# A change to a kernel

A Trainium2 kernel in raw Bass. Each change is traced through the code before it is run; then its result is given, and at the end why.

## The inputs

From the reference program:

~~~python
kernel_name = 'mk_lm_tower_d1_tok_ids256_r4_e57e85'
~~~

The reference program's inputs, by name, type and shape:

~~~text
x: int32 [32, 128]
fside_BS_continuous_positions: float32 [32, 128]
L0_tok_emb: float32 [64, 64]
L0_tok_locality_shapes: float32 [64, 4]
L0_tok_w1: float32 [128, 64, 7]
L0_tok_b1: float32 [128]
L0_tok_w2: float32 [64, 128, 5]
L0_tok_b2: float32 [64]
L0_tok_w3: float32 [1, 64, 3]
L0_tok_b3: float32 [1]
L0_tok_multiscale_widths: float32 [4]
L0_tok_scale_weights: float32 [4]
L0_attn_Wq: float32 [64, 512]
L0_attn_bq: float32 [512]
L0_attn_Wk: float32 [64, 512]
L0_attn_bk: float32 [512]
L0_attn_Wv: float32 [64, 512]
L0_attn_bv: float32 [512]
L0_attn_Wo: float32 [512, 64]
L0_attn_bo: float32 [64]
L0_ffn_Wq_pk: float32 [64, 512]
L0_ffn_pk_keys: float32 [2, 64, 8, 32]
L0_ffn_Wq: float32 [64, 512]
L0_ffn_keys_table: float32 [32768, 64]
L0_ffn_values_table: float32 [32768, 64]
L0_ffn_Wo: float32 [512, 64]
~~~

## The kernel

This version passes the check below. Parts that the changes do not touch are left out, as marked.

~~~python
import math
from contextlib import ExitStack
import numpy as np
import concourse.bass as bass
from concourse import mybir
F32 = mybir.dt.float32
F16 = mybir.dt.float16
I32 = mybir.dt.int32
U32 = mybir.dt.uint32
ALU = mybir.AluOpType
ACT = mybir.ActivationFunctionType
AX_X = mybir.AxisListType.X
B, S, D = 32, 128, 64
VOCAB = 64
C1, C2 = 128, 64
K1, K2, K3 = 7, 5, 3
NSC = 4
H = 8
LAT = 512
NK, DK = 64, 32
TOP = 16
ROWS = NK * NK
HM = 2
HG = H - HM
TG = 128 // TOP
NT = S // TG
QB = 32 // TG
NG = 8
BLOCKS = NT // NG
NV = ROWS // 128
PV = 4
PARTS = NV // PV
PBUF = 4
EARLY = ((), (0, 1, 2, 3), (4, 5), ())
LATE = (6, 7)
KVW = 2 * D
PHI = (1.0 + math.sqrt(5.0)) / 2.0
PHI_INV = float(np.float32(1.0 / PHI))
PHI_INT = 1618.0
TTT_SCALE = PHI_INT / 8.0
SIN_C = PHI * math.sqrt(2.0) * 51.85
COS_C = math.pi / PHI
ROUND = 12582912.0
TWO_PI = 6.283185
LN_EPS = 1e-5
LOWEST = -3.4e38
MASKED = -3.0e38
PAIRS_OF = [TOP // (a + 1) for a in range(TOP)]
NCAND = sum(PAIRS_OF)
NPICK = -(-NCAND // 4) * 4
HALF_ROWS = float(ROWS // 2)
LAST_RUNS = PAIRS_OF.index(1)
CONSTS = {}
# ... lines 54 to 59 left out
NCONST = _at
def score_slot(h):
    return 4 * (h % 2) + h // 2
def shape_constants():
    c = np.zeros((128, NCONST), np.float32)
    p = np.arange(128)
    def put(name, value):
        a, b = CONSTS[name]
        c[:, a:b] = value
# ... lines 69 to 75 left out
    put("rowno", np.where(own_token, np.tile(np.arange(NV), TG)[None, :], -1))
# ... lines 77 to 82 left out
def build(nc, d):
    ctx = ExitStack()
    with ctx:
        def sb(name, shape, dt=F32):
            return ctx.enter_context(nc.sbuf_tensor(name, shape, dt))
        def sem(name):
            return ctx.enter_context(nc.semaphore(name))
# ... lines 90 to 113 left out
        def const(name, parts=128):
            a, b = CONSTS[name]
            return cst[0:parts, a:b]
        ident = const("ident")
# ... lines 118 to 155 left out
        attn_t = sb("attn_t", [128, H, S])
# ... lines 157 to 175 left out
        number16 = sb("number16", [128, NPICK], F16)
# ... lines 177 to 190 left out
        kv = sb("kv", [128, H, KVW])
        f_kt = wide[0:D, 3, :, :]
# ... lines 193 to 199 left out
        ps = [ctx.enter_context(nc.psum_tensor(f"bank{i}", [128, 512], F32)) for i in range(2)]
        ps_a, ps_b = ps
        ps_s = ctx.enter_context(nc.psum_tensor("scores", [128, H, S], F32))
        ps_t = ctx.enter_context(nc.psum_tensor("turned", [128, H, S], F32))
        ps_kv = ctx.enter_context(nc.psum_tensor("kvsum", [128, H, KVW], F32))
# ... lines 205 to 232 left out
        qkv_done, q_copied, k_copied, v_copied = (
            sem("qkv_done"), sem("q_copied"), sem("k_copied"), sem("v_copied"))
        scores_done, abs_done, scores_used, shifted, exp_done = (
            sem("scores_done"), sem("abs_done"), sem("scores_used"), sem("shifted"), sem("exp_done"))
        prob_set, damp_turn, damp_exp, damp_cos, damp_sin, damped = (
            sem("prob_set"), sem("damp_turn"), sem("damp_exp"), sem("damp_cos"), sem("damp_sin"), sem("damped"))
        turned_done, turned_copied = sem("turned_done"), sem("turned_copied")
# ... lines 240 to 245 left out
        rows_ready, rows_spread = sem("rows_ready"), sem("rows_spread")
        rows_taken = sem("rows_taken")
        landed = [sem(f"landed{g}") for g in range(NG)]
        wmask_set, hot_set, sides_found = sem("wmask_set"), sem("hot_set"), sem("sides_found")
        filled, w_copied = sem("filled"), sem("w_copied")
        last_done, last_copied = sem("last_done"), sem("last_copied")
        table_in = [sem(f"table_in{n}") for n in range(PBUF)]
        table_used = sem("table_used")
        group_used = [sem(f"group_used{g}") for g in range(NG)]
        kept = sem("kept")
        kv_copied = sem("kv_copied")
        fq_done, fq_copied, fk_done, fk_copied = (
            sem("fq_done"), sem("fq_copied"), sem("fk_done"), sem("fk_copied"))
        fsim_done, fsim_used, fshifted, fexp_done, fprob_set = (
            sem("fsim_done"), sem("fsim_used"), sem("fshifted"), sem("fexp_done"), sem("fprob_set"))
# ... lines 261 to 264 left out
        class Steps:
            def __init__(self, eng, own):
                self.eng, self.own, self.n = eng, own, 0
            def finish(self):
                self.settle()
                self.eng.sem_clear(self.own)
                self.n = 0
            def step(self, ins):
                ins.then_inc(self.own, 1)
                self.n += 1
            def settle(self):
                self.eng.wait_ge(self.own, self.n)
            def link(self, ins):
                self.step(ins)
                self.settle()
        weight_loads = [
            (cst[:, :], d["consts"][:, :]), (row_base[:, :], d["row_base"][:, :]),
# ... lines 282 to 296 left out
        N_FIRST = 12
        N_LOADS = 16 * (len(weight_loads) - N_FIRST + len(key_loads))
        def fill_bank(n):
            at = 4 * (n % 2)
            return ps_s[:, at:at + 4, :].rearrange("p a b -> p (a b)")
        block = ctx.enter_context(nc.Block())
        def b_is(b, n):
            return isinstance(b, int) and b == n
        def stages(b):
            return {"search": b < B, "field": b < B - 1, "combine": 1 <= b <= B, "rear": 2 <= b <= B + 1}
        FULL = {"search": True, "field": True, "combine": True, "rear": True}
        LOOP = (2, B - 1)
        def run_slots(eng, slot, loop_end=LOOP[1]):
            for b in range(LOOP[0]):
                slot(b, **stages(b))
            with eng.Fori(LOOP[0], loop_end) as b:
                slot(b, **FULL)
            for b in range(loop_end, B + 2):
                slot(b, **stages(b))
        @block.sync
        def _(sp):
            def load(b):
                sp.dma_start(ids[:, :], d["ids"][bass.ds(b * S, S)].partition_broadcast(VOCAB)).then_inc(ids_in, 16)
                sp.dma_start(pos[:, :], d["pos"][bass.ds(b * S, S)].partition_broadcast(128)).then_inc(pos_in, 16)
            def load_part(n):
                head, part = divmod(n, PARTS)
                table = d["table"][(HG + head) * ROWS:(HG + head + 1) * ROWS, :]
                sp.dma_start(last_table[:, n % PBUF, :, :],
                             table.rearrange("(q v) n -> q v n", v=NV)[:, part * PV:(part + 1) * PV, :]
                             ).then_inc(table_in[n % PBUF], 16)
            def slot(b, search, field, combine, rear):
                if field and not b_is(b, B - 2):
                    sp.wait_ge(onehot_set, b + 2)
                    sp.wait_ge(z_set, b + 2)
                    load(b + 2)
                if combine:
                    for part in range(HM * PARTS):
                        if part >= PBUF or not b_is(b, 1):
                            sp.wait_ge(table_used, HM * PARTS * (b - 1) + part - PBUF + 1)
                        load_part(part)
                if rear:
                    sp.wait_ge(out_set, b - 1)
                    sp.dma_start(d["out"][bass.ds((b - 2) * S, S), :], out_sb[:, :]).then_inc(stored, 16)
# ... lines 340 to 353 left out
        def _(pool):
            own = Steps(pool, pool_step)
            def gather(b, odd, first=False):
                live = rows_live[:, odd, :, :]
                pool.wait_ge(rows_ready, b + 1)
                own.link(pool.tensor_tensor(live, rows_t[:, :, 0:HG],
                                             row_base[:, :].unsqueeze(1).to_broadcast([128, NT, HG]), ALU.add))
                pool.sem_inc(rows_taken, 1)
                for g in range(NG):
                    own.settle()
                    if not first:
                        pool.wait_ge(group_used[g], b)
                    for block in range(g * BLOCKS, (g + 1) * BLOCKS):
                        for h in range(HG):
                            pool.indirect_dma_start(
                                gat[:, block * HG + h, :], None, d["table"][:, :],
                                bass.IndirectOffsetOnAxis(rows_live[:, odd, block, h:h + 1], 0)
                            ).then_inc(landed[g], 16)
# ... lines 372 to 380 left out
        def _(act):
            own = Steps(act, act_step)
            A = nc.scalar.activation
            def gates_and_convolutions(b):
                act.wait_ge(conv1_sum, b + 1)
                A(conv1[:, K2 // 2:K2 // 2 + S], ps_conv1, ACT.Gelu, bias=b1[:, 0:1]).then_inc(conv1_act, 1)
                act.wait_ge(conv2_sum, b + 1)
                A(conv2[:, K3 // 2:K3 // 2 + S], ps_conv2, ACT.Gelu, bias=b2[:, 0:1]).then_inc(conv2_act, 1)
                act.wait_ge(conv3_sum, b + 1)
                A(ECTX, ps_conv3, ACT.Exp, scale=-1.0, bias=neg_b3[:, 0:1]).then_inc(gate_exp, 1)
            def wave_of(b):
                act.wait_ge(turn_set, b + 1)
                A(wave[:, :, :], turn[:, :, :], ACT.Sin, scale=TWO_PI).then_inc(wave_done, 1)
            def gauss_of(b):
                act.wait_ge(looked_up, b + 1)
                own.step(A(EAMP, looked[:, D + 2:D + 3], ACT.Exp, scale=-1.0))
                act.wait_ge(z_set, b + 1)
                own.link(A(gauss[:, :, :], z[:, :, :], ACT.Square))
                A(gauss[:, :, :], gauss[:, :, :], ACT.Exp, scale=-0.5).then_inc(gauss_done, 1)
            def deviation(b, n):
                act.wait_ge(var_set, 2 * b + n + 1)
                A(SD, VAR, ACT.Sqrt, scale=1.0 / D, bias=const("lneps")).then_inc(sd_done, 1)
            def keep_projections(b):
                act.wait_ge(qkv_done, b + 1)
                A(qt[:, :, :], ps_q, ACT.Copy).then_inc(q_copied, 1)
                A(kt[:, :, :], ps_k, ACT.Copy).then_inc(k_copied, 1)
                A(vt[:, :], ps_v, ACT.Copy).then_inc(v_copied, 1)
            def keep_scores(b):
                act.wait_ge(scores_done, b + 1)
                A(big_a[:, :, :], ps_s[:, :, :], ACT.Abs, scale=TTT_SCALE).then_inc(abs_done, 1)
            def keep_sums(r):
                act.wait_ge(group_used[NG - 1], r + 1)
                A(kv[:, 0:HG, :], ps_kv[:, 0:HG, :], ACT.Copy).then_inc(kv_copied, 1)
            def keep_w(b, m):
                if m > 0:
                    act.wait_ge(last_done, HM * b + m)
                for n in range(NT // 2):
                    act.wait_ge(filled, NT // 2 * (HM * b + m) + n + 1)
                    A(wide_w[:, :, n * 2 * TG:(n + 1) * 2 * TG].rearrange("p v t -> p t v"),
                      fill_bank(n).rearrange("p (t v) -> p t v", v=NV), ACT.Copy).then_inc(w_copied, 1)
            def keep_last(b):
                act.wait_ge(last_done, HM * (b + 1))
                A(kv[:, HG:H, :], ps_last, ACT.Copy).then_inc(last_copied, 1)
            def slot(b, search, field, combine, rear):
                r = b - 2
                if field:
                    gates_and_convolutions(b + 1)
                if search:
                    act.wait_ge(shifted, b + 1)
                    A(big_a[:, :, :], big_d[:, :, :], ACT.Exp).then_inc(exp_done, 1)
                if search:
                    act.wait_ge(prob_set, b + 1)
                    own.link(A(big_c[:, :, :], big_a[:, :, :], ACT.Square))
                    A(big_c[:, :, :], big_c[:, :, :], ACT.Exp, scale=-1.0 / PHI).then_inc(damp_exp, 1)
                    act.wait_ge(damp_turn, b + 1)
                    A(big_b[:, :, :], big_b[:, :, :], ACT.Sin, scale=TWO_PI).then_inc(damp_sin, 1)
                    A(big_d[:, :, :], big_a[:, :, :], ACT.Sin, scale=-COS_C, bias=const("halfpi")).then_inc(damp_cos, 1)
                if rear:
                    keep_sums(r)
                    act.wait_ge(fk_done, r + 1)
                    if search:
                        act.wait_ge(damp_turn, b + 1)
                    A(f_kt, ps_t[0:D, :, :], ACT.Copy).then_inc(fk_copied, 1)
                if search:
                    act.wait_ge(turned_done, b + 1)
                    A(attn_t[:, :, :], ps_t[:, :, :], ACT.Copy).then_inc(turned_copied, 1)
                    act.wait_ge(ctx_done, b + 1)
                    A(ctx_t[:, :, :], ps_ctx, ACT.Copy).then_inc(ctx_copied, 1)
                if field:
                    wave_of(b + 1)
                if search:
                    deviation(b, 1)
                    act.wait_ge(pkq_done, b + 1)
                    A(ctx_t[:, :, :], ps_ctx, ACT.Copy).then_inc(pkq_copied, 1)
                if rear:
                    act.wait_ge(fshifted, r + 1)
                    A(f_b[:, :, :], f_a[:, :, :], ACT.Exp).then_inc(fexp_done, 1)
                if field:
                    gauss_of(b + 1)
                if rear:
                    act.wait_ge(fturned_done, r + 1)
                    A(f_t[:, :, :], ps_t[:, :, :], ACT.Copy).then_inc(fturned_copied, 1)
                    act.wait_ge(fctx_done, r + 1)
                    A(f_ctx[:, :, :], ps_ctx, ACT.Copy).then_inc(fctx_copied, 1)
                if combine:
                    keep_w(b - 1, 0)
                if field and not b_is(b, 0):
                    deviation(b + 1, 0)
                if search:
                    act.wait_ge(best_found, b + 1)
                    A(picks, best_nof[:, :, :].unsqueeze(3).to_broadcast([128, H, TOP, NPICK]),
                      ACT.Copy).then_inc(best_spread, 1)
                    act.wait_ge(best_shifted, b + 1)
                    A(weight[:, :, :], weight[:, :, :], ACT.Exp).then_inc(best_exp, 1)
                if combine:
                    keep_w(b - 1, 1)
                if b_is(b, 0):
                    deviation(b + 1, 0)
                if field:
                    keep_projections(b + 1)
                if combine:
                    keep_last(b - 1)
                if field:
                    keep_scores(b + 1)
                if own.n:
                    own.finish()
            for dst, src in weight_loads[1:N_FIRST:2]:
                act.dma_start(dst, src).then_inc(loaded, 16)
            act.wait_ge(loaded, 16 * N_FIRST)
            act.wait_ge(ready, 2)
            gates_and_convolutions(0)
            wave_of(0)
            gauss_of(0)
            deviation(0, 0)
            keep_projections(0)
            keep_scores(0)
# ... lines 497 to 499 left out
        def _(dve):
            own = Steps(dve, dve_step)
            step, settle, link = own.step, own.settle, own.link
            V = nc.vector
            def over_keys(x):
                return x.unsqueeze(2).to_broadcast([128, H, S])
            def normalise(src, n, b):
                link(V.tensor_reduce(SUM, src, AX_X, ALU.add))
                link(V.tensor_scalar(MEAN, SUM, 1.0 / D, None, ALU.mult))
                link(V.tensor_scalar(xc[:, :], src, MEAN, None, ALU.subtract))
                link(V.tensor_tensor(sq[:, :], xc[:, :], xc[:, :], ALU.mult))
                V.tensor_reduce(VAR, sq[:, :], AX_X, ALU.add).then_inc(var_set, 1)
                dve.wait_ge(sd_done, 2 * b + n + 1)
                step(V.reciprocal(RS, SD))
                link(V.tensor_scalar(VAR, VAR, 1.0 / D, LN_EPS, ALU.mult, ALU.add))
                link(V.tensor_scalar(NEWT, RS, RS, VAR, ALU.mult, ALU.mult))
                link(V.tensor_scalar(NEWT, NEWT, -0.5, 1.5, ALU.mult, ALU.add))
                V.tensor_scalar(xn[:, 0:D], xc[:, :], RS, NEWT, ALU.mult, ALU.mult).then_inc(xn_set, 1)
            def best16(groups, values, spare, out, numbers):
                for u in groups:
                    step(V.max(out[:, u, 0:8], values[:, u, :]))
                settle()
                for u in groups:
                    step(V.max_index(numbers[:, u, 0:8], out[:, u, 0:8], values[:, u, :]))
                    step(V.match_replace(spare[:, u, :], out[:, u, 0:8], values[:, u, :], LOWEST))
                settle()
                for u in groups:
                    step(V.max(out[:, u, 8:16], spare[:, u, :]))
                settle()
                for u in groups:
                    step(V.max_index(numbers[:, u, 8:16], out[:, u, 8:16], spare[:, u, :]))
                settle()
            def one_hot(b):
                dve.wait_ge(ids_in, 16 * (b + 1))
                V.tensor_scalar(onehot[:, K1 // 2:K1 // 2 + S], ids[:, :], const("vocab", VOCAB), None,
                                ALU.is_equal).then_inc(onehot_set, 1)
            def field_turns(b):
# ... lines 537 to 543 left out
                step(V.tensor_scalar(PHASE, looked[:, D + 3:D + 4], 0.5, 0.25, ALU.mult, ALU.add))
                settle()
                step(V.reciprocal(rwidth[:, :], width[:, :]))
                dve.wait_ge(pos_in, 16 * (b + 1))
                step(V.tensor_scalar(xd[:, :], pos[:, :], CENTER, None, ALU.subtract))
                settle()
                for s in range(NSC):
                    step(V.tensor_scalar(turn[:, s, :], xd[:, :], rwidth[:, s:s + 1], 16.0, ALU.mult, ALU.min))
                settle()
                V.tensor_scalar(z[:, :, :], turn[:, :, :], -16.0, None, ALU.max).then_inc(z_set, 1)
                dve.wait_ge(z_set, b + 1)
# ... lines 555 to 573 left out
            def first_norm(b):
                dve.wait_ge(field_done, b + 1)
                link(V.tensor_copy(h1[:, :], ps_field))
                normalise(h1[:, :], 0, b)
            def keep_xt(b):
                dve.wait_ge(xt_done, 2 * b + 1)
                V.tensor_copy(xt[0:D, :], ps_xt[0:D, :]).then_inc(xt_copied, 1)
            def floors(b):
                dve.wait_ge(abs_done, b + 1)
                link(V.tensor_copy(big_i[:, :, :], big_a[:, :, :]))
                link(V.tensor_tensor(big_b[:, :, :], big_i[:, :, :], big_a[:, :, :], ALU.is_gt))
                link(V.tensor_tensor(big_c[:, :, :], big_i[:, :, :], big_b[:, :, :], ALU.subtract))
            def lattice_weights(b):
                link(V.tensor_scalar(big_i[:, :, :], big_c[:, :, :], 1.0 / 3.0, 0.25, ALU.mult, ALU.add))
                link(V.scalar_tensor_tensor(big_b[:, :, :], big_i[:, :, :], 3.0, big_c[:, :, :],
                                            ALU.mult, ALU.is_equal))
                link(V.tensor_scalar(big_b[:, :, :], big_b[:, :, :], PHI_INV - 1.0, 1.0, ALU.mult, ALU.add))
                V.scalar_tensor_tensor(big_c[:, :, :], ps_s[:, :, :], 0.125, big_b[:, :, :],
                                       ALU.mult, ALU.mult).then_inc(scores_used, 1)
                dve.wait_ge(scores_used, b + 1)
                link(V.tensor_reduce(hstat[:, 0, :], big_c[:, :, :], AX_X, ALU.max))
                V.tensor_tensor(big_d[:, :, :], big_c[:, :, :], over_keys(hstat[:, 0, :]),
                                ALU.subtract).then_inc(shifted, 1)
                dve.wait_ge(exp_done, b + 1)
                link(V.tensor_reduce(hstat[:, 1, :], big_a[:, :, :], AX_X, ALU.add))
                link(V.reciprocal(hstat[:, 2, :], hstat[:, 1, :]))
                V.tensor_tensor(big_a[:, :, :], big_a[:, :, :], over_keys(hstat[:, 2, :]),
                                ALU.mult).then_inc(prob_set, 1)
                dve.wait_ge(prob_set, b + 1)
                link(V.tensor_scalar(big_b[:, :, :], big_a[:, :, :], SIN_C / (2 * math.pi), None, ALU.mult))
                link(V.tensor_scalar(big_i[:, :, :].bitcast(F32), big_b[:, :, :], ROUND, -ROUND, ALU.add, ALU.add))
                V.tensor_tensor(big_b[:, :, :], big_b[:, :, :], big_i[:, :, :].bitcast(F32),
                                ALU.subtract).then_inc(damp_turn, 1)
            def damp(b):
                dve.wait_ge(damp_exp, b + 1)
                dve.wait_ge(damp_sin, b + 1)
                link(V.tensor_tensor(big_b[:, :, :], big_b[:, :, :], big_c[:, :, :], ALU.mult))
                dve.wait_ge(damp_cos, b + 1)
                link(V.tensor_tensor(big_b[:, :, :], big_b[:, :, :], big_d[:, :, :], ALU.add))
                V.tensor_tensor(big_a[:, :, :], big_a[:, :, :], big_b[:, :, :], ALU.mult).then_inc(damped, 1)
            def second_norm(b):
                dve.wait_ge(out_done, b + 1)
                link(V.tensor_tensor(h2[:, :], h1[:, :], ps_out, ALU.add))
                normalise(h2[:, :], 1, b)
                dve.wait_ge(xt_done, 2 * b + 2)
                V.tensor_copy(xt2[:, :], ps_xt[0:D, :]).then_inc(xt_copied, 1)
            sims = big_b[:, :, :].rearrange("p h s -> p (h s)").rearrange("p (u k) -> p u k", k=NK)
            spare = big_c[:, :, :].rearrange("p h s -> p (h s)").rearrange("p (u k) -> p u k", k=NK)
            def best_of_sides(b):
                dve.wait_ge(sim_done, b + 1)
                V.tensor_copy(big_b[:, :, :], ps_s[:, :, :]).then_inc(sims_copied, 1)
                settle()
                dve.wait_ge(sims_copied, b + 1)
                best16(range(2 * H), sims, spare, top, top_no)
                dve.sem_inc(sides_found, 1)
            def best_pairs(b):
                step(V.tensor_copy(top_nof[:, 0:H, :], top_no[:, 0:H, :]))
                step(V.tensor_scalar(top_nof[:, H:2 * H, :], top_no[:, H:2 * H, :], float(NK), -HALF_ROWS,
                                     ALU.mult, ALU.add))
                settle()
                for src, dst in ((top, cand), (top_nof, cand_row)):
                    at = 0
                    for a in range(LAST_RUNS):
                        n = PAIRS_OF[a]
                        step(V.tensor_tensor(dst[:, :, at:at + n], src[:, H:2 * H, 0:n],
                                             src[:, 0:H, a:a + 1].to_broadcast([128, H, n]), ALU.add))
                        at += n
                    n = TOP - LAST_RUNS
                    step(V.tensor_tensor(dst[:, :, at:at + n], src[:, 0:H, LAST_RUNS:TOP],
                                         src[:, H:2 * H, 0:1].to_broadcast([128, H, n]), ALU.add))
                settle()
                best16(range(H), cand, cand2, best, best_no)
                V.tensor_copy(best_nof[:, :, :], best_no[:, :, :]).then_inc(best_found, 1)
                V.tensor_tensor(weight[:, :, :], best[:, :, :], best[:, :, 0:1].to_broadcast([128, H, TOP]),
                                ALU.subtract).then_inc(best_shifted, 1)
            def spread(src, dst):
                return V.tensor_tensor(dst.rearrange("p (h t r) -> p h t r", h=H, t=TG),
                                       src[:, :, :].unsqueeze(2).to_broadcast([128, H, TG, TOP]),
                                       const("placeof").unsqueeze(1).unsqueeze(3).to_broadcast([128, H, TG, TOP]),
                                       ALU.mult)
            def pick_rows(b):
                flat = picks.rearrange("p h r c -> p (h r) c")
                dve.wait_ge(best_spread, b + 1)
                link(V.tensor_tensor(flat, flat, number16[:, :].unsqueeze(1).to_broadcast([128, H * TOP, NPICK]),
                                     ALU.is_equal))
                link(V.tensor_tensor(picks, picks, cand_row[:, :, :].unsqueeze(2).to_broadcast([128, H, TOP, NPICK]),
                                     ALU.mult))
            def row_numbers(b):
                flat = picks.rearrange("p h r c -> p (h r) c")
                for n in (NPICK // 2, NPICK // 4):
                    link(V.tensor_tensor(flat[:, :, 0:n], flat[:, :, 0:n], flat[:, :, n:2 * n], ALU.add))
                with nc.allow_low_precision("a sum of one number and zeros"):
                    link(V.tensor_reduce(row_no[:, :, :].rearrange("p h r -> p (h r)"), flat[:, :, 0:NPICK // 4],
                                         AX_X, ALU.add))
                spread(row_no, spread_rows).then_inc(rows_spread, 1)
                dve.wait_ge(best_exp, b + 1)
                link(V.tensor_reduce(hstat[:, 0, :], weight[:, :, :], AX_X, ALU.add))
                link(V.reciprocal(hstat[:, 1, :], hstat[:, 0, :]))
                link(V.tensor_tensor(weight[:, :, :], weight[:, :, :],
                                     hstat[:, 1, :].unsqueeze(2).to_broadcast([128, H, TOP]), ALU.mult))
                spread(weight, spread_weight).then_inc(picks_set, 1)
            def hand_over(b):
                dve.wait_ge(picks_turned, b + 1)
                if not b_is(b, 0):
                    dve.wait_ge(rows_taken, b)
                step(V.tensor_copy(weight_t[:, :, :], ps_w.rearrange("p (h g) -> p g h", h=H)))
                V.tensor_scalar(rows_t[:, :, :], ps_no.rearrange("p (h g) -> p g h", h=H), HALF_ROWS, None,
                                ALU.add).then_inc(rows_ready, 1)
            def weight_masks(b):
                dve.wait_ge(rows_ready, b + 1)
                if not b_is(b, 0):
                    dve.wait_ge(group_used[NG - 1], b)
                for w in range(QB):
                    ins = V.tensor_tensor(
                        wmask[:, :, w * TG:(w + 1) * TG].rearrange("p (q w h) t -> p q w h t", w=QB, h=HG)[:, :, w],
                        weight_t[:, :, 0:HG].rearrange("p (q w) h -> p q w h", w=QB)[:, :, w]
                        .unsqueeze(3).to_broadcast([128, NT // QB, HG, TG]),
                        const("tokenof").unsqueeze(1).unsqueeze(1).to_broadcast([128, NT // QB, HG, TG]),
                        ALU.mult)
                    if w < QB - 1:
                        step(ins)
                ins.then_inc(wmask_set, 1)
            def last_factors(b):
                dve.wait_ge(rows_ready, b + 1)
                link(V.tensor_copy(last_row[:, :, :], rows_t[:, :, HG:H]))
                link(V.tensor_scalar(last_q[:, :, :], last_row[:, :, :], 1.0 / NV, -0.5 + 0.5 / NV, ALU.mult, ALU.add))
                link(V.tensor_scalar(last_q[:, :, :], last_q[:, :, :], ROUND, -ROUND, ALU.add, ALU.add))
                link(V.scalar_tensor_tensor(last_v[:, :, :], last_q[:, :, :], -float(NV), last_row[:, :, :],
                                            ALU.mult, ALU.add))
            def hot_factors(m, blocks):
                for g in blocks:
                    step(V.tensor_scalar(hot_q[:, g, :], const("number"), last_q[:, g, m:m + 1],
                                         weight_t[:, g, HG + m:HG + m + 1], ALU.is_equal, ALU.mult))
                    step(V.tensor_scalar(hot_v[:, g, :], const("rowno"), last_v[:, g, m:m + 1], None,
                                         ALU.is_equal))
            def slot(b, search, field, combine, rear):
                r = b - 2
                if field:
                    one_hot(b + 1)
                if rear:
                    step(V.tensor_copy(h2_2[:, :], h2_1[:, :]))
                    step(V.tensor_copy(xt2_2[:, :], xt2_1[:, :]))
                    settle()
                if combine:
                    step(V.tensor_copy(h2_1[:, :], h2[:, :]))
                    step(V.tensor_copy(xt2_1[:, :], xt2[:, :]))
                if rear or combine:
                    settle()
                    dve.sem_inc(kept, 1)
                if search and rear:
                    dve.wait_ge(last_done, HM * (b - 1))
                if search:
                    floors(b)
                if rear and combine:
                    hand_over(b - 1)
                if search:
                    lattice_weights(b)
                if search:
                    damp(b)
                if combine:
                    weight_masks(b - 1)
                if rear:
                    dve.wait_ge(fq_done, r + 1)
                    V.tensor_scalar(f_qt[:, :, :], ps_s[0:D, :, :], 0.125, None, ALU.mult).then_inc(fq_copied, 1)
                if field:
                    field_turns(b + 1)
                if combine:
                    last_factors(b - 1)
                    hot_factors(0, range(NT // 2))
                if search:
                    second_norm(b)
                if rear:
                    dve.wait_ge(fsim_done, r + 1)
                    V.tensor_tensor(f_b[:, :, :], ps_s[:, :, :],
                                    const("causal").unsqueeze(1).to_broadcast([128, H, S]),
                                    ALU.add).then_inc(fsim_used, 1)
                    dve.wait_ge(fsim_used, r + 1)
                    link(V.tensor_reduce(f_stat[:, 0, :], f_b[:, :, :], AX_X, ALU.max))
                    V.tensor_tensor(f_a[:, :, :], f_b[:, :, :], over_keys(f_stat[:, 0, :]),
                                    ALU.subtract).then_inc(fshifted, 1)
                if combine:
                    hot_factors(0, range(NT // 2, NT))
                    settle()
                    dve.sem_inc(hot_set, 1)
                if search:
                    best_of_sides(b)
                if rear:
                    dve.wait_ge(fexp_done, r + 1)
                    link(V.tensor_reduce(f_stat[:, 1, :], f_b[:, :, :], AX_X, ALU.add))
                    link(V.reciprocal(f_stat[:, 2, :], f_stat[:, 1, :]))
                    V.tensor_tensor(f_a[:, :, :], f_b[:, :, :], over_keys(f_stat[:, 2, :]),
                                    ALU.mult).then_inc(fprob_set, 1)
                if field:
                    field_basis(b + 1)
                if search:
                    best_pairs(b)
                if combine:
                    settle()
                    dve.wait_ge(filled, NT // 2 * (HM * (b - 1) + 1))
                    hot_factors(1, range(NT))
                    settle()
                    dve.sem_inc(hot_set, 1)
                if field and not b_is(b, 0):
                    first_norm(b + 1)
                if search:
                    pick_rows(b)
                if field and not b_is(b, 0):
                    keep_xt(b + 1)
                if search:
                    row_numbers(b)
                if b_is(b, 0):
                    hand_over(b)
                    first_norm(b + 1)
                    keep_xt(b + 1)
                if rear:
                    dve.wait_ge(fout_done, r + 1)
                    dve.wait_ge(stored, 16 * (r + 1))
                    V.tensor_tensor(out_sb[:, :], h2_2[:, :], ps_out, ALU.add).then_inc(out_set, 1)
                    settle()
                    dve.wait_ge(out_set, r + 1)
                own.finish()
            step(V.memset(onehot[:, :], 0.0))
            step(V.memset(conv1[:, :], 0.0))
            step(V.memset(conv2[:, :], 0.0))
            step(V.memset(xn[:, :], 0.0))
            step(V.memset(cand_row[:, :, :], 0.0))
            step(V.memset(wmask[:, :, :], 0.0))
            step(V.memset(xt[D:D + 1, :], 1.0))
# ... lines 802 to 804 left out
            step(V.tensor_tensor(scale_w2[:, :], scale_weight[:, :], scale_weight[:, :], ALU.mult))
            step(V.tensor_copy(number16[:, :], const("number")[:, 0:NPICK]))
            step(V.tensor_copy(blockof16[:, :], const("blockof")))
            V.tensor_scalar(neg_b3[:, :], b3[:, :], -1.0, None, ALU.mult).then_inc(ready, 1)
            settle()
            one_hot(0)
            field_turns(0)
# ... lines 812 to 817 left out
        def _(pe):
            mm = nc.tensor.matmul
            turn_ = nc.tensor.transpose
            def fixed_wait_first():
                pe.wait_ge(ready, 2)
            def convolve(b):
                pe.wait_ge(onehot_set, b + 1)
                for k in range(K1):
                    ins = mm(ps_conv1, w1[:, k, :], onehot[:, k:k + S], start=(k == 0), stop=(k == K1 - 1))
                ins.then_inc(conv1_sum, 1)
                mm(ps_look, onehot[:, K1 // 2:K1 // 2 + S], vocab_rows[:, :], start=True,
                   stop=True).then_inc(lookup_done, 1)
                pe.wait_ge(conv1_act, b + 1)
                for k in range(K2):
                    ins = mm(ps_conv2, w2[:, k, :], conv1[:, k:k + S], start=(k == 0), stop=(k == K2 - 1))
                ins.then_inc(conv2_sum, 1)
                pe.wait_ge(conv2_act, b + 1)
                for k in range(K3):
                    ins = mm(ps_conv3, conv2[:, k:k + S], w3[:, k:k + 1], start=(k == 0), stop=(k == K3 - 1))
                ins.then_inc(conv3_sum, 1)
            def field_product(b):
                pe.wait_ge(amps_set, b + 1)
                mm(ps_field, basis[:, :], amps[:, :], start=True, stop=True).then_inc(field_done, 1)
            def turn_first_norm(b):
                pe.wait_ge(xn_set, 2 * b + 1)
                turn_(ps_xt, xn[:, :], ident).then_inc(xt_done, 1)
            def projections(b):
                pe.wait_ge(xt_copied, 2 * b + 1)
                for c in range(4):
                    mm(ps_q[:, c, :], wq[:, 128 * c:128 * (c + 1)], xt[:, :], start=True, stop=True)
                    mm(ps_k[:, c, :], wk[:, 128 * c:128 * (c + 1)], xt[:, :], start=True, stop=True)
                mm(ps_v, xt[:, :], wv[:, :], start=True, stop=True).then_inc(qkv_done, 1)
            def scores(b):
                pe.wait_ge(q_copied, b + 1)
                pe.wait_ge(k_copied, b + 1)
                for h in range(H):
                    at = D * (h % 2)
                    ins = mm(ps_s[:, score_slot(h), :], qt[at:at + D, h // 2, :], kt[at:at + D, h // 2, :],
                             start=True, stop=True)
                ins.then_inc(scores_done, 1)
            def sum_rows(b, groups):
                for g in groups:
                    pe.wait_ge(landed[g], 16 * BLOCKS * HG * (b + 1))
                    for block in range(g * BLOCKS, (g + 1) * BLOCKS):
                        at = block // QB * 32
                        for h in range(HG):
                            n = block * HG + h
                            ins = mm(ps_kv[at:at + 32, h, :], wmask[:, n, :], gat[:, n, :],
                                     start=(block % QB == 0 and h % 4 == 0),
                                     stop=(block % QB == QB - 1 and h in (3, HG - 1)))
                    ins.then_inc(group_used[g], 1)
            def fill_w(b, m):
                pe.wait_ge(hot_set, HM * b + m + 1)
                for n in range(NT // 2):
                    fixed_wait_first()
                    if n >= 2 or m > 0:
                        pe.wait_ge(w_copied, NT // 2 * (HM * b + m) + n - 1)
                    for g in (2 * n, 2 * n + 1):
                        at = g % 2 * TG * NV
                        ins = mm(fill_bank(n)[:, at:at + TG * NV], hot_q[:, g, :], hot_v[:, g, :],
                                 start=True, stop=True)
                    ins.then_inc(filled, 1)
            def multiply_last(b, m):
                fixed_wait_first()
                pe.wait_ge(w_copied, NT // 2 * (HM * b + m + 1))
                for part in range(PARTS):
                    n = m * PARTS + part
                    fixed_wait_first()
                    pe.wait_ge(table_in[n % PBUF], 16 * (HM * PARTS // PBUF * b + n // PBUF + 1))
                    for v in range(part * PV, (part + 1) * PV):
                        ins = mm(ps_last[:, m, :], wide_w[:, v, :], last_table[:, n % PBUF, v % PV, :],
                                 start=(v == 0), stop=(v == NV - 1))
                    ins.then_inc(table_used, 1)
                pe.wait_ge(table_used, HM * PARTS * b + (m + 1) * PARTS)
                pe.sem_inc(last_done, 1)
            def turn_picks(b):
                fixed_wait_first()
                if not b_is(b, 0):
                    pe.wait_ge(last_copied, b)
                for src, dst, block_of, is_set in (
                        (spread_rows, ps_no, blockof16[:, :], rows_spread),
                        (spread_weight, ps_w, const("blockof"), picks_set)):
                    pe.wait_ge(is_set, b + 1)
                    for h in range(H):
                        ins = mm(dst[:, h * NT:(h + 1) * NT], src[:, h * 128:(h + 1) * 128],
                                 block_of, start=True, stop=True)
                ins.then_inc(picks_turned, 1)
            def turn_keys(r, free, n):
                pe.wait_ge(free, n)
                pe.wait_ge(kv_copied, r + 1)
                for h in range(H):
                    ins = turn_(ps_t[:, h, :], kv[:, h, :], ident)
                ins.then_inc(fk_done, 1)
            def table_queries(r):
                pe.wait_ge(kept, r + 2)
                for h in range(H):
                    ins = mm(ps_s[0:D, h, :], f_wq[:, D * h:D * (h + 1)], xt2_2[:, :], start=True, stop=True)
                ins.then_inc(fq_done, 1)
            def slot(b, search, field, combine, rear):
                r = b - 2
                if field:
                    convolve(b + 1)
                if rear and not search:
                    fixed_wait_first()
                    table_queries(r)
                    sum_rows(r, LATE)
                    turn_keys(r, rows_ready, B)
                elif rear:
                    sum_rows(r, LATE)
                    turn_keys(r, v_copied, b + 1)
                    fixed_wait_first()
                    pe.wait_ge(scores_used, b + 1)
                    table_queries(r)
                if rear:
                    pe.wait_ge(fk_copied, r + 1)
                if search:
                    pe.wait_ge(v_copied, b + 1)
                    pe.wait_ge(damped, b + 1)
                    for h in range(H):
                        ins = turn_(ps_t[:, h, :], big_a[:, score_slot(h), :], ident)
                    ins.then_inc(turned_done, 1)
                    pe.wait_ge(turned_copied, b + 1)
                    for h in range(H):
                        at = D * (h % 2)
                        ins = mm(ps_ctx[at:at + D, h // 2, :], vt[:, D * h:D * (h + 1)], attn_t[:, h, :],
                                 start=True, stop=True)
                    ins.then_inc(ctx_done, 1)
                    if field:
                        pe.wait_ge(looked_up, b + 2)
                    pe.wait_ge(ctx_copied, b + 1)
                    for c in range(4):
                        mm(ps_out, ctx_t[:, c, :], wo[:, c, :], start=(c == 0), stop=False)
                    mm(ps_out, ones[:, :], bo[:, :], start=False, stop=True).then_inc(out_done, 1)
                if rear:
                    pe.wait_ge(fq_copied, r + 1)
                    for h in range(H):
                        ins = mm(ps_s[:, h, :], f_qt[:, h, :], f_kt[:, h, :], start=True, stop=True)
                    ins.then_inc(fsim_done, 1)
                if combine:
                    pe.wait_ge(wmask_set, b)
                    sum_rows(b - 1, EARLY[0])
                if search:
                    pe.wait_ge(xn_set, 2 * b + 2)
                    turn_(ps_xt, xn[:, :], ident).then_inc(xt_done, 1)
                    pe.wait_ge(xt_copied, 2 * b + 2)
                    for c in range(4):
                        ins = mm(ps_ctx[:, c, :], f_wpk[:, 128 * c:128 * (c + 1)], xt2[:, :], start=True, stop=True)
                    ins.then_inc(pkq_done, 1)
                    pe.wait_ge(pkq_copied, b + 1)
                    if rear:
                        pe.wait_ge(fsim_used, r + 1)
                    else:
                        pe.wait_ge(scores_used, b + 1)
                    for c in range(4):
                        ins = mm(ps_s[:, 2 * c:2 * c + 2, :].rearrange("p a b -> p (a b)"), ctx_t[:, c, :],
                                 pkbd[:, c, :], start=True, stop=True)
                    ins.then_inc(sim_done, 1)
                if combine:
                    sum_rows(b - 1, EARLY[1])
                if rear:
                    pe.wait_ge(fprob_set, r + 1)
                    for h in range(H):
                        ins = turn_(ps_t[:, h, :], f_a[:, h, :], ident)
                    ins.then_inc(fturned_done, 1)
                    pe.wait_ge(fturned_copied, r + 1)
                    for h in range(H):
                        at = D * (h % 2)
                        ins = mm(ps_ctx[at:at + D, h // 2, :], kv[:, h, D:KVW], f_t[:, h, :], start=True, stop=True)
                    ins.then_inc(fctx_done, 1)
                if combine:
                    if search:
                        pe.wait_ge(sides_found, b + 1)
                    if rear:
                        pe.wait_ge(fsim_used, r + 1)
                    fill_w(b - 1, 0)
                if field:
                    field_product(b + 1)
                if combine:
                    multiply_last(b - 1, 0)
                    fill_w(b - 1, 1)
                if b_is(b, 0):
                    turn_picks(b)
                if field:
                    turn_first_norm(b + 1)
                    fixed_wait_first()
                    pe.wait_ge(sims_copied, b + 1)
                    if combine:
                        pe.wait_ge(w_copied, NT // 2 * HM * b)
                    projections(b + 1)
                if combine:
                    multiply_last(b - 1, 1)
                    sum_rows(b - 1, EARLY[2])
                if field:
                    scores(b + 1)
                if rear:
                    pe.wait_ge(fctx_copied, r + 1)
                    for c in range(4):
                        ins = mm(ps_out, f_ctx[:, c, :], f_wo[:, c, :], start=(c == 0), stop=(c == 3))
                    ins.then_inc(fout_done, 1)
                if combine:
                    sum_rows(b - 1, EARLY[3])
                if search and not b_is(b, 0):
                    turn_picks(b)
            pe.wait_ge(loaded, 16 * N_FIRST)
# ... lines 1022 to 1029 left out
def kernel(**inputs):
# ... lines 1031 to 1059 left out
    for name, value in layout.items():
        value = np.ascontiguousarray(value)
        arrays[f"in_{name}"] = value
        d[name] = nc.dram_tensor(f"in_{name}", value.shape, mybir.dt.from_np(value.dtype), kind="ExternalInput").ap()
    d["out"] = nc.dram_tensor("out", (B * S, D), F32, kind="ExternalOutput").ap()
# ... lines 1065 to 1068 left out
~~~

## The check

Each version is built for the chip and then run in the instruction-level simulator with its race detector on. The run must end, and the outputs must be finite and agree with the reference within bounds. A version can fail by a data race, a semaphore race, a deadlock, NaN or inf, wrong values, a read of memory that it has not written, or a refusal by the build. The simulator fills memory that was never written with NaN and refuses most reads of bytes that still belong to an earlier tile.

## Change 1, to the kernel above

~~~diff
--- before.py
+++ after.py
@@ -408,9 +408,6 @@
             def keep_scores(b):
                 act.wait_ge(scores_done, b + 1)
                 A(big_a[:, :, :], ps_s[:, :, :], ACT.Abs, scale=TTT_SCALE).then_inc(abs_done, 1)
-            def keep_sums(r):
-                act.wait_ge(group_used[NG - 1], r + 1)
-                A(kv[:, 0:HG, :], ps_kv[:, 0:HG, :], ACT.Copy).then_inc(kv_copied, 1)
             def keep_w(b, m):
                 if m > 0:
                     act.wait_ge(last_done, HM * b + m)
@@ -435,15 +432,15 @@
                     act.wait_ge(damp_turn, b + 1)
                     A(big_b[:, :, :], big_b[:, :, :], ACT.Sin, scale=TWO_PI).then_inc(damp_sin, 1)
                     A(big_d[:, :, :], big_a[:, :, :], ACT.Sin, scale=-COS_C, bias=const("halfpi")).then_inc(damp_cos, 1)
-                if rear:
-                    keep_sums(r)
+                if search:
+                    act.wait_ge(turned_done, b + 1)
+                    A(attn_t[:, :, :], ps_t[:, :, :], ACT.Copy).then_inc(turned_copied, 1)
+                if rear:
                     act.wait_ge(fk_done, r + 1)
                     if search:
                         act.wait_ge(damp_turn, b + 1)
-                    A(f_kt, ps_t[0:D, :, :], ACT.Copy).then_inc(fk_copied, 1)
-                if search:
-                    act.wait_ge(turned_done, b + 1)
-                    A(attn_t[:, :, :], ps_t[:, :, :], ACT.Copy).then_inc(turned_copied, 1)
+                    A(f_kt, ps_kv[0:D, :, :], ACT.Copy).then_inc(fk_copied, 1)
+                if search:
                     act.wait_ge(ctx_done, b + 1)
                     A(ctx_t[:, :, :], ps_ctx, ACT.Copy).then_inc(ctx_copied, 1)
                 if field:
@@ -464,18 +461,16 @@
                     A(f_ctx[:, :, :], ps_ctx, ACT.Copy).then_inc(fctx_copied, 1)
                 if combine:
                     keep_w(b - 1, 0)
-                if field and not b_is(b, 0):
-                    deviation(b + 1, 0)
                 if search:
                     act.wait_ge(best_found, b + 1)
                     A(picks, best_nof[:, :, :].unsqueeze(3).to_broadcast([128, H, TOP, NPICK]),
                       ACT.Copy).then_inc(best_spread, 1)
                     act.wait_ge(best_shifted, b + 1)
                     A(weight[:, :, :], weight[:, :, :], ACT.Exp).then_inc(best_exp, 1)
+                if field:
+                    deviation(b + 1, 0)
                 if combine:
                     keep_w(b - 1, 1)
-                if b_is(b, 0):
-                    deviation(b + 1, 0)
                 if field:
                     keep_projections(b + 1)
                 if combine:
@@ -651,11 +646,13 @@
                                        src[:, :, :].unsqueeze(2).to_broadcast([128, H, TG, TOP]),
                                        const("placeof").unsqueeze(1).unsqueeze(3).to_broadcast([128, H, TG, TOP]),
                                        ALU.mult)
-            def pick_rows(b):
+            def find_picks(b):
                 flat = picks.rearrange("p h r c -> p (h r) c")
                 dve.wait_ge(best_spread, b + 1)
-                link(V.tensor_tensor(flat, flat, number16[:, :].unsqueeze(1).to_broadcast([128, H * TOP, NPICK]),
+                step(V.tensor_tensor(flat, flat, number16[:, :].unsqueeze(1).to_broadcast([128, H * TOP, NPICK]),
                                      ALU.is_equal))
+            def pick_rows(b):
+                settle()
                 link(V.tensor_tensor(picks, picks, cand_row[:, :, :].unsqueeze(2).to_broadcast([128, H, TOP, NPICK]),
                                      ALU.mult))
             def row_numbers(b):
@@ -728,6 +725,9 @@
                     hand_over(b - 1)
                 if search:
                     lattice_weights(b)
+                if rear:
+                    dve.wait_ge(group_used[NG - 1], r + 1)
+                    V.tensor_copy(kv[:, 0:HG, :], ps_kv[:, 0:HG, :]).then_inc(kv_copied, 1)
                 if search:
                     damp(b)
                 if combine:
@@ -768,18 +768,20 @@
                 if search:
                     best_pairs(b)
                 if combine:
-                    settle()
-                    dve.wait_ge(filled, NT // 2 * (HM * (b - 1) + 1))
-                    hot_factors(1, range(NT))
+                    for n in range(NT // 2):
+                        settle()
+                        dve.wait_ge(filled, NT // 2 * HM * (b - 1) + n + 1)
+                        hot_factors(1, (2 * n, 2 * n + 1))
                     settle()
                     dve.sem_inc(hot_set, 1)
                 if field and not b_is(b, 0):
                     first_norm(b + 1)
                 if search:
-                    pick_rows(b)
+                    find_picks(b)
                 if field and not b_is(b, 0):
                     keep_xt(b + 1)
                 if search:
+                    pick_rows(b)
                     row_numbers(b)
                 if b_is(b, 0):
                     hand_over(b)
@@ -902,40 +904,38 @@
                         ins = mm(dst[:, h * NT:(h + 1) * NT], src[:, h * 128:(h + 1) * 128],
                                  block_of, start=True, stop=True)
                 ins.then_inc(picks_turned, 1)
-            def turn_keys(r, free, n):
-                pe.wait_ge(free, n)
+            def turn_keys(r):
                 pe.wait_ge(kv_copied, r + 1)
+                pe.wait_ge(last_copied, r + 1)
                 for h in range(H):
-                    ins = turn_(ps_t[:, h, :], kv[:, h, :], ident)
+                    ins = turn_(ps_kv[:, h, :], kv[:, h, :], ident)
                 ins.then_inc(fk_done, 1)
-            def table_queries(r):
-                pe.wait_ge(kept, r + 2)
+            def table_queries(slot_no):
+                pe.wait_ge(kept, slot_no)
                 for h in range(H):
                     ins = mm(ps_s[0:D, h, :], f_wq[:, D * h:D * (h + 1)], xt2_2[:, :], start=True, stop=True)
                 ins.then_inc(fq_done, 1)
             def slot(b, search, field, combine, rear):
                 r = b - 2
+                if search:
+                    pe.wait_ge(v_copied, b + 1)
                 if field:
                     convolve(b + 1)
-                if rear and not search:
+                if rear:
                     fixed_wait_first()
-                    table_queries(r)
+                    if search:
+                        pe.wait_ge(scores_used, b + 1)
+                    table_queries(b)
                     sum_rows(r, LATE)
-                    turn_keys(r, rows_ready, B)
-                elif rear:
-                    sum_rows(r, LATE)
-                    turn_keys(r, v_copied, b + 1)
-                    fixed_wait_first()
-                    pe.wait_ge(scores_used, b + 1)
-                    table_queries(r)
-                if rear:
-                    pe.wait_ge(fk_copied, r + 1)
-                if search:
-                    pe.wait_ge(v_copied, b + 1)
+                if search:
                     pe.wait_ge(damped, b + 1)
                     for h in range(H):
                         ins = turn_(ps_t[:, h, :], big_a[:, score_slot(h), :], ident)
                     ins.then_inc(turned_done, 1)
+                if rear:
+                    fixed_wait_first()
+                    turn_keys(r)
+                if search:
                     pe.wait_ge(turned_copied, b + 1)
                     for h in range(H):
                         at = D * (h % 2)
@@ -950,6 +950,7 @@
                     mm(ps_out, ones[:, :], bo[:, :], start=False, stop=True).then_inc(out_done, 1)
                 if rear:
                     pe.wait_ge(fq_copied, r + 1)
+                    pe.wait_ge(fk_copied, r + 1)
                     for h in range(H):
                         ins = mm(ps_s[:, h, :], f_qt[:, h, :], f_kt[:, h, :], start=True, stop=True)
                     ins.then_inc(fsim_done, 1)
~~~

### Trace

**Step 1, the hunks in order.**
- ACT: `keep_sums` is removed, with its wait on `group_used[NG - 1]`, its read of `ps_kv` and its `kv_copied` increment.
- ACT slot: the `attn_t` copy moves before the `f_kt` copy, and `f_kt` now reads `ps_kv[0:D]` instead of `ps_t[0:D]`.
- ACT slot: `deviation(b + 1, 0)` moves behind the `picks` spread and the weight Exp.
- DVE: `pick_rows` splits into `find_picks` and `pick_rows`, with `keep_xt` between them.
- DVE: a `tensor_copy` of `ps_kv` heads 0..5 into `kv` is added after `lattice_weights`.
- DVE: `hot_factors(1, ...)` becomes eight pairs, each with its own `filled` wait.
- PE: `turn_keys` writes `ps_kv` and waits on `kv_copied` and `last_copied`. `table_queries` takes `b` and comes first. `v_copied` moves to the slot top, and `fk_copied` moves to just before the field similarities.

**Step 2, sizes and operand rules.** `ps_kv` is [128, 8, 128] fp32, 4096 B per partition, two banks, the same shape as `ps_t`. Each head's transpose writes 512 B inside one bank. DVE reads PSUM and writes SBUF with one fp32 input, and ACT reads [64, 8, 128] into `f_kt`. All are legal, and no space is added.

**Step 3, is `kv` complete before the transposes?** At b=2, r=0, heads 0..5 come from the DVE copy, which increments `kv_copied` to 1. Heads 6 and 7 come from `keep_last(0)` in ACT slot 1, giving `last_copied` = 1. PE waits for both at r+1 = 1. At b=17 both thresholds are 16. At b=33 they are 32, and `keep_last(31)` ran in ACT slot 32. Both sources are covered by name.

**Step 4, may DVE read `ps_kv` while PE writes it?** DVE waits for `group_used[7]` at r+1, which rides on the last matmul of group 7. The Trainium skill's tensor engine page states that matmuls complete in program order, so group 6 and all earlier groups are finished too. PE's next write to `ps_kv` is `turn_keys`, behind `kv_copied`. No bank overlap remains there.

**Step 5, may the turned keys be overwritten before ACT reads them?** After `fk_done`, PE writes the contexts and `ps_out`. It then waits for `fk_copied` at r+1, and only later calls `sum_rows(b - 1, EARLY[1])`. `EARLY[0]` is empty, and even its call sits below that wait. The aliases `ps_ctx`, `ps_out`, `ps_last`, `ps_no` and `ps_w` are in left-out lines. `ps_last` in bank 1 of `ps_kv` would already have set `keep_last` against `sum_rows(EARLY[2])` with no order between them. The printed evidence does not put it there, but the placement is not shown.

**Step 6, do the accumulation bits survive transposes in `ps_kv`?** Blocks 0..3 accumulate in quadrant 0, up to blocks 12..15 in quadrant 3. Each quadrant's first block starts at h=0 and at h=4, one start per bank. By the PSUM page of the Trainium skill, each start clears its whole bank in that quadrant, so heads 1..3 and 5 overwrite the transposes' leftovers. The transposes come after groups 6 and 7 of r and before group 0 of r+1, so no open sum is crossed.

**Step 7, overwriting `kv`.** The DVE write in slot b could meet PE's reads from slot b-1: the transposes and `kv[:, h, D:KVW]`. Both precede `sum_rows(r, LATE)` on PE, and DVE waits for its last increment. ACT's `keep_last(b - 1)` waits for `last_done`, which PE raises after `fctx` of slot b. The heads written by the two engines are disjoint.

**Step 8, `ps_t` after the lost guards.** The old `turn_keys` waited for `v_copied`, or for `rows_ready` at B. In search slots PE now waits for `v_copied` b+1 and `damped` b+1. `damped` follows `hand_over(b - 1)` in DVE order, and through `exp_done` it follows ACT's `keep_last` of the slot before. In slots 32 and 33 the first write to `ps_t` is behind `fprob_set`; in slot 32 that follows `hand_over(31)`. Any reader of `ps_t` that the old guards protected is still ahead of the write.

**Step 9, `f_kt` written later.** ACT still waits for `damp_turn`, and `fk_done` now follows PE's `damped` wait. Its reader waits for `fk_copied`. Old readers of `wide` on PE come before `fk_done`. DVE writes after `damped`, such as `hot_factors(0, ...)`, would already have been able to hit a live `f_kt` in the old order, so disjointness was needed before. `attn_t`'s former reader also precedes `turned_done`.

**Step 10, is there a cycle early in slot b?** DVE runs `lattice_weights` (`scores_used`, `prob_set`, `damp_turn`) and then waits for group 7. PE needs `v_copied` from the previous slot, `onehot_set`, the ACT gates, `scores_used` and `kept` at b. Then it sums LATE, whose rows depend on `rows_ready` b-1 from DVE slot b-1. Those are all earlier than DVE's wait. DVE goes on to `damped`, PE raises `turned_done` and `fk_done`, and ACT copies in that same order before `ctx_done`. In slot 0, `v_copied` 1 comes from `keep_projections(0)` in the ACT prologue. `kept` reaches 1 at slot 1, 2 at slot 2 and 33 at slot 33. The order closes without a cycle.

**Step 11, queries moved ahead of LATE.** They write `ps_s` only after `scores_used` b+1, when DVE has read the scores. In slot 32 there are no scores, and the last W banks were waited out by `multiply_last`.

**Step 12, `deviation` moved.** DVE emits `best_found` and `best_shifted`, then `first_norm(b + 1)` waits for `sd_done`. Of the waits that the move puts ahead of its Sqrt, ACT needs just those two. At b=0 `best_exp` is still ahead of `deviation(1, 0)`, as `row_numbers(0)` requires. At b=5 the var threshold is 2·6+1 = 13. Might `picks` now land on live bytes, since it no longer trails `var_set`? Its placement is left out. Slot 31 (combine, no deviation) and slot 0 (field, late deviation) already wrote it without that order.

**Step 13, factors in pairs.** At b=1 the waits are `filled` >= 1..8; at b=32 they are 497..504. Fill n reads exactly blocks 2n and 2n+1 and increments afterwards, so each pair is free when rewritten. `fill_w(b - 1, 1)` waits for `hot_set` after all eight. The fills of m=0 need only `keep_w(b - 1, 0)`, which comes before ACT's new waits.

**Step 14, split picks.** `find_picks` counts its step, `keep_xt` touches `xt`, and `pick_rows` opens with `settle()` before reading `picks`. The read after write on DVE is held by the semaphore.

**Step 15, weighing.** No fault followed from the printed lines. The riskiest new access is the key transposes written over `ps_kv`. It is closed by `pe.wait_ge(kv_copied, r + 1)` before and `pe.wait_ge(fk_copied, r + 1)` after. Hidden aliases leave some doubt; the forecast is a pass.

Verdict before the run: it passes the check (chance of passing: 88 in 100).

### Result

The version passed the check.

## Why change 1 passed

A near version failed with a data race:

~~~text
RaceCondition: Single-core race (core 0)
READ(kv) without proper synchronization with prior op WRITE(kv) which is Activation instruction #1410, but this READ is only synchronized with Activation instructions through #1409.
Prior Instruction I-1991 : ACT Activation wait:S[last_done]>=64 out=[dt.float32@kv_set+768:[[1024, 128], [1, 256]]] in=[dt.float32@turned_set+768:[[1024, 128], [1, 256]], 0, 1, 0] func=ActivationFunctionType.Copy  update:S[last_copied]++1
[cut]
~~~

From that version to this one:

~~~diff
--- before.py
+++ after.py
@@ -907,4 +907,5 @@
             def turn_keys(r):
                 pe.wait_ge(kv_copied, r + 1)
+                pe.wait_ge(last_copied, r + 1)
                 for h in range(H):
                     ins = turn_(ps_kv[:, h, :], kv[:, h, :], ident)
~~~

`keep_last` writes heads 6 and 7 of `kv` on the Activation engine, and `turn_keys` reads all eight heads on PE. The passing kernel ran `keep_sums` on that engine after the previous slot's `keep_last`, so `kv_copied` covered both writes. Change 1 moves the copy of heads 0..5 to DVE, so in slot 33 `kv_copied` no longer proves the Activation write for r=31 finished. `pe.wait_ge(last_copied, r + 1)` restores that.

The near version lacks only this line. Its message names the write: `S[last_done]>=64` is `HM * (b + 1)` at b=31, and offset 768 is head 6 × 128, 256 wide. That is `keep_last(31)`, issued in slot 32. The message does not name the read's instruction; it is likely the key transposes for r=31 in slot 33.

Earlier rounds were covered another way. `turn_picks(b)` waits for `last_copied` at b, so in slot b-1 it waits for b-1 = r+1. It last runs in slot 31, with value 31, which covers r=30. Nothing printed gives PE value 32 before slot 33 except the added wait.

The rule comes from the message: a read must be synchronized with the prior write on its engine, here through #1410, not #1409. That the wait supplies this comes from the code.

The trace in hindsight. Step 3 decided it: it finds two writers of `kv` and matches each to its own wait, up to `last_copied` 32 at slot 33. It does not say that only the last slot depends on that wait.

Two steps are false in their words. Step 10 says that the LATE rows depend on `rows_ready` b-1 "from DVE slot b-1". At b=2 that value comes from `hand_over(0)` in slot 0, since slot 1 has no `hand_over`; it is still earlier than DVE's wait, so the conclusion stands. Step 13: "The fills of m=0 need only `keep_w(b - 1, 0)`". They also wait for `hot_set`, `ready` and, in the slots that have them, `sides_found` and `fsim_used`. DVE issues the first, third and fourth before its `filled` waits, so the conclusion stands.

Steps 5, 9 and 12 rested on placements left out: `ps_last` and the other aliases, `wide`, and `picks`. The pass settles for the simulator that none of these races there; it settles nothing about the chip.

To carry over. When a copy moves to another engine, list every write that the old engine's semaphore covered through program order, and check that each still reaches the reader, above all in the last slots, where waits of stages no longer running drop out.
